# A change to a kernel

A Trainium2 kernel in raw Bass. Each change is traced through the code before it is run; then its result is given, and at the end why.

## The inputs

From the reference program:

~~~python
kernel_name = 'mk_adj_resnorm_d4_adj_r2_5634e0'
~~~

The reference program's inputs, by name, type and shape:

~~~text
x: float32 [32, 256, 128]
adj: int32 [32, 256, 256]
L0_gnn_W: float32 [128, 128]
L0_gnn_a_src: float32 [128]
L0_gnn_a_dst: float32 [128]
L1_gnn_W: float32 [128, 128]
L1_gnn_a: float32 [256]
L2_gnn_a0: float32 [128, 1]
L2_gnn_a1: float32 [128, 1]
L2_gnn_a2: float32 [128, 1]
L2_gnn_a3: float32 [128, 1]
L2_gnn_bias: float32 [128]
L3_gnn_adj: float32 [1]
L3_gnn_weight: float32 [4, 128, 128]
L3_gnn_bias: float32 [128]
~~~

## The kernel

This version passes the check below.

~~~python
from contextlib import ExitStack
import concourse.bass as bass
from concourse import mybir
P = 128
SLOPE = 0.2
EPS = 1e-5
ALU = mybir.AluOpType
ACT = mybir.ActivationFunctionType
AX = mybir.AxisListType
F32 = mybir.dt.float32
BF16 = mybir.dt.bfloat16
F16 = mybir.dt.float16
BIG = 1e30
UP = 4096.0
LOGIT_CAP = 24.0
TINY = 1e-30
I32 = mybir.dt.int32
GEN_PE = ["adjT"]
for _l in "01":
    GEN_PE += [n + _l for n in ("xT", "h", "dst", "pT", "out")]
GEN_PE += ["xT2"] + [f"score{r}" for r in range(4)] + ["out2", "xT3", "xw", "out3"]
GEN_ACT = ["adjT"]
for _l in "01":
    GEN_ACT += [n + _l for n in ("xT", "h", "sum", "exp", "pT")]
GEN_ACT += ["xT2"]
for _r in "0123":
    GEN_ACT += ["score" + _r, "sigmoid" + _r]
GEN_ACT += ["xT3", "xw"]
LN_STEPS = ["res", "stats", "aggr", "var", "norm"]
GEN_DVE = ["adj", "edge", "none0", "none1"]
for _l in "01":
    GEN_DVE += [n + _l for n in ("leaky", "keep", "mask", "max", "negmax", "rinv")] + [n + _l for n in LN_STEPS]
GEN_DVE += ["xTa"]
for _r in "0123":
    GEN_DVE += ["leaky2" + _r, "pick" + _r] + (["sum" + _r] if _r != "0" else [])
GEN_DVE += ["add2"] + [n + "2" for n in LN_STEPS] + ["rel3", "add3"] + [n + "3" for n in LN_STEPS]
GEN_POOL = [f"pow{l}" for l in range(4)]
def done(steps, g, name):
    return g * len(steps) + steps.index(name) + 1
U = 8
H = U // 2
FAST_PE = ["maskT"] + [n + l for l in "01" for n in ("xT", "h", "spread", "out")] + ["xT2", "score", "out2", "agg", "out3"]
FAST_ACT = ["maskT"] + [n + l for l in "01" for n in ("xT", "h", "grow", "factors", "scale", "norm")]
FAST_ACT += ["xT2", "xTa", "sigmoid", "norm2", "high", "agg", "norm3"]
FAST_LN = ["res", "stats", "aggr", "var", "center"]
FAST_DVE = ["raw", "mask", "off"] + [n + l for l in "01" for n in ["dmax", "shift", "weight", "rsum", "rinv"] + FAST_LN]
FAST_DVE += ["alpha"] + [n + "2" for n in FAST_LN] + ["low"] + [n + "3" for n in FAST_LN]
FAST_POOL = ["odd", "odd_sq", "odds", "pow0", "pow1", "bias2", "pow2", "bias3", "pow3"]
WHOLE = tuple(n + l for n in ("factors", "shift", "rsum", "rinv", "var", "center", "pow") for l in "0123")
PAIRS = [((0, 0), None)]
for _l in range(4):
    PAIRS += [((_l, 1), (_l, 0)), ((_l + 1, 0) if _l < 3 else None, (_l, 1))]
def total(steps):
    return sum(1 if n in WHOLE else H for n in steps)
def at(steps, t, name, u):
    before = total(steps[:steps.index(name)])
    return t * total(steps) + before + (0 if name in WHOLE else u % H) + 1
def res_gnn_kernel(nc, x, adj, W0, a_src0, a_dst0, W1, a1, a2_0, a2_1, a2_2, a2_3, bias2, adj3, W3, bias3, out):
    B, N, D = x.shape
    NB = N // P
    R = W3.shape[0]
    assert D == P and NB == 2 and R == 4
    HC = D + 2
    x_blocks = x.rearrange("g (b p) d -> g p b d", p=P)
    out_blocks = out.rearrange("g (b p) d -> g p b d", p=P)
    adj_blocks = adj.rearrange("g (b p) n -> g p b n", p=P)
    with ExitStack() as ctx:
        def sb(name, shape, dt=F32):
            return ctx.enter_context(nc.sbuf_tensor(name, shape, dt))
        def bank(name, shape, dt=F32):
            return ctx.enter_context(nc.psum_tensor(name, shape, dt))
        def sem(name):
            return ctx.enter_context(nc.semaphore(name))
        zero = sb("zero", [P, P])
        ident = sb("ident", [P, P])
        ident_bf = sb("ident_bf", [P, P], BF16)
        minus_half = sb("minus_half", [P, H, NB])
        w_nat = sb("w_nat", [P, 2, D])
        a_col = sb("a_col", [P, 2, 2])
        a_rep = sb("a_rep", [P, 2, 2, P])
        w_ext = sb("w_ext", [P, 2, HC])
        wd_rep = sb("wd_rep", [P, 2, P])
        a2 = sb("a2", [P, 4])
        w3 = sb("w3", [P, R, D])
        bias = sb("bias", [P, 2, NB, D])
        banks = bank("banks", [P, 8, 512])
        ps = [banks[:, u, :] for u in range(U)]
        ps_adjT = banks[:, 0, 0:NB * N // 2].bitcast(BF16).rearrange("p (b n) -> p b n", b=NB)
        ps_xT = banks[:, 1, :]
        ps_h = banks[:, 2, :]
        ps_d = banks[:, 3, :]
        ps_p = banks[:, 4, :].rearrange("p (b n) -> p b n", b=NB)
        ps_o = banks[:, 5, :].rearrange("p (b n) -> p b n", n=D)
        ps_xw = banks[:, 6:8, :]
        def each(name, shape, dt=F32):
            return [sb(f"{name}_{u}", shape, dt) for u in range(U)]
        wait_carrier = sb("wait_carrier", [P, 1])
        ws_rep = sb("ws_rep", [P, 2, P])
        big_ident = sb("big_ident", [P, P], BF16)
        x_in = each("x_in", [P, NB, D])
        adj_in = each("adj_in", [P, NB, N], I32)
        raw = each("raw", [P, NB, N], BF16)
        mask = each("mask", [P, NB, N], BF16)
        maskT = each("maskT", [P, NB, N], BF16)
        off = each("off", [P, NB, N], BF16)
        xs = each("xs", [P, NB, D])
        x_out = each("x_out", [P, NB, D])
        xb = each("xb", [P, NB, D])
        fxT = each("fxT", [P, N])
        fxTa = each("fxTa", [P, N])
        fh_all = sb("fh_all", [P, U, NB, HC + 2])
        fh = [fh_all[:, u, :, :] for u in range(U)]
        vals = each("vals", [P, NB, D + 1])
        dmax = sb("dmax", [P, U])
        dmax8 = sb("dmax8", [P, U])
        shift = sb("shift", [P, U, NB])
        fac = sb("fac", [P, 2, U, NB])
        grow = each("grow", [P, N])
        wgt_all = sb("wgt_all", [P, U, NB, N])
        wgt = [wgt_all[:, u, :, :] for u in range(U)]
        sg_all = sb("sg_all", [P, U, 2, NB, N])
        sg = [sg_all[:, u, :, :, :] for u in range(U)]
        odd = [sg[u][:, 0, :, :] for u in range(U)]
        odd_sq = [sg[u][:, 1, :, :] for u in range(U)]
        hi = each("hi", [P, NB, D], F16)
        lo = each("lo", [P, NB, D], F16)
        aggT = fxT
        frow = sb("frow", [P, U, NB])
        finv = sb("finv", [P, U, NB])
        fmv = sb("fmv", [P, U, NB, 2])
        fcenter = sb("fcenter", [P, U, NB])
        fvar = sb("fvar", [P, U, NB])
        frstd = sb("frstd", [P, U, NB])
        fres = each("fres", [P, NB, D])
        fstats = each("fstats", [P, NB, 6])
        xg = xs[0]
        adj_i = adj_in[0]
        adj_bf = raw[0]
        adjT = maskT[0]
        xT = fxT[0]
        h = fh[0][:, :, 0:HC]
        pages = sg_all[:, :, :, :, :].rearrange("p u k b n -> p (u k) b n")
        none = pages[:, 0:2, :, :]
        rel = pages[:, 2:6, :, :]
        e, em, pr, prT, sig, pick, edge = (pages[:, 6 + k, :, :] for k in range(7))
        xw = pages[:, 13:15, :, :].rearrange("p k b n -> p k (b n)")
        xTa = wgt_all[:, 0:2, :, :].rearrange("p k b n -> p (k b) n")
        res = fres[0]
        mx = sb("mx", [P, NB])
        neg_mx = sb("neg_mx", [P, NB])
        row_sum = sb("row_sum", [P, NB])
        row_inv = sb("row_inv", [P, NB])
        stats = sb("stats", [P, NB, 6])
        mv = sb("mv", [P, NB, 2])
        var_eps = sb("var_eps", [P, NB])
        rstd = sb("rstd", [P, NB])
        odd_sum = sb("odd_sum", [P, 2, NB, N])
        logit_max = sb("logit_max", [P, 2, H, NB, 2])
        logit_min = sb("logit_min", [P, 2, H, NB, 2])
        row_min = sb("row_min", [P, 2, H, NB])
        bad = sb("bad", [P, 9])
        ones_col = sb("ones_col", [P, 1])
        redo_f = sb("redo_f", [1, 1])
        redo_i = sb("redo_i", [1, 1], I32)
        weights_in = sem("weights_in")
        fast_adj_in = [sem(f"fast_adj_in_{u}") for u in range(U)]
        fast_x_in = [sem(f"fast_x_in_{u}") for u in range(U)]
        fast_pe = [sem(f"fast_pe_{k}") for k in range(2)]
        fast_act = [sem(f"fast_act_{k}") for k in range(2)]
        fast_dve = [sem(f"fast_dve_{k}") for k in range(2)]
        fast_pool = [sem(f"fast_pool_{k}") for k in range(2)]
        fast_stored = [sem(f"fast_stored_{k}") for k in range(2)]
        met_set = sem("met_set")
        bad_step = sem("bad_step")
        bad_summed = sem("bad_summed")
        redo_set = sem("redo_set")
        zero_set = sem("zero_set")
        ident_set = sem("ident_set")
        ident_bf_set = sem("ident_bf_set")
        a_rep_set = sem("a_rep_set")
        wT_made = sem("wT_made")
        w_ext_set = sem("w_ext_set")
        gen_in = sem("gen_in")
        gen_pe = sem("gen_pe")
        gen_act = sem("gen_act")
        gen_dve = sem("gen_dve")
        gen_pool = sem("gen_pool")
        gen_out = sem("gen_out")
        loads = [
            (w_nat[:, 0, :], W0), (w_nat[:, 1, :], W1),
            (a_col[:, 0, 0:1], a_src0.rearrange("(p a) -> p a", a=1)),
            (a_col[:, 0, 1:2], a_dst0.rearrange("(p a) -> p a", a=1)),
            (a_col[:, 1, 0:1], a1[0:D].rearrange("(p a) -> p a", a=1)),
            (a_col[:, 1, 1:2], a1[D:2 * D].rearrange("(p a) -> p a", a=1)),
            (a2[:, 0:1], a2_0), (a2[:, 1:2], a2_1), (a2[:, 2:3], a2_2), (a2[:, 3:4], a2_3),
            (w3[:, :, :], W3.rearrange("r d o -> d r o")),
        ]
        for k, bb in ((0, bias2), (1, bias3)):
            for b in range(NB):
                loads.append((bias[:, k, b, :], bb.rearrange("(a d) -> a d", a=1).to_broadcast([P, D])))
        WEIGHTS = 16 * (len(loads) - U)
        T = B // U
        block = ctx.enter_context(nc.Block())
        @block.sync
        def _(sp):
            for n, (dst, src) in enumerate(loads):
                sp.dma_start(dst, src).then_inc(weights_in if n < len(loads) - U else fast_stored[n % 2], 16)
            def fast_load_adj(t, u):
                sp.dma_start(adj_in[u][:, :, :], adj_blocks[t * U + u]).then_inc(fast_adj_in[u], 16)
            def fast_load_x(t, u):
                sp.dma_start(x_in[u][:, :, :], x_blocks[t * U + u]).then_inc(fast_x_in[u], 16)
            def fast_store(t, u):
                sp.wait_ge(fast_act[u // H], at(FAST_ACT, t, "norm3", u))
                sp.dma_start(out_blocks[t * U + u], x_out[u][:, :, :]).then_inc(fast_stored[u // H], 16)
            for u in range(U):
                fast_load_adj(0, u)
                fast_load_x(0, u)
            with sp.Fori(0, T - 1) as t:
                for u in range(U):
                    sp.wait_ge(fast_dve[u // H], at(FAST_DVE, t, "raw", u))
                    fast_load_adj(t + 1, u)
                for u in range(U):
                    sp.wait_ge(fast_dve[u // H], at(FAST_DVE, t, "res0", u))
                    fast_load_x(t + 1, u)
                for u in range(U):
                    fast_store(t, u)
            for u in range(U):
                fast_store(T - 1, u)
            for k in range(2):
                sp.wait_ge(fast_stored[k], 16 * H * (T + 1))
            sp.wait_ge(redo_set, 1)
            with sp.If(sp.value_load(redo_i[0:1, 0:1], min_val=0, max_val=1)):
                def load(g):
                    sp.dma_start(xg[:, :, :], x_blocks[g]).then_inc(gen_in, 16)
                    sp.dma_start(adj_i[:, :, :], adj_blocks[g]).then_inc(gen_in, 16)
                def store(g):
                    sp.wait_ge(gen_dve, done(GEN_DVE, g, "norm3"))
                    sp.dma_start(out_blocks[g], xg[:, :, :]).then_inc(gen_out, 16)
                load(0)
                with sp.Fori(0, B - 1) as g:
                    store(g)
                    sp.wait_ge(gen_out, g * 16 + 16)
                    load(g + 1)
                store(B - 1)
                sp.wait_ge(gen_out, B * 16)
        @block.gpsimd
        def _(pool):
            nc.gpsimd.memset(zero[:, :], 0.0).then_inc(zero_set, 1)
            nc.gpsimd.memset(minus_half[:, :, :], -0.5).then_inc(ident_set, 1)
            pool.wait_ge(zero_set, 1)
            nc.gpsimd.affine_select(out=ident[:, :], in_=zero[:, :], compare_op=ALU.not_equal, fill=1.0,
                                    base=0, pattern=[[-1, P]], channel_multiplier=1).then_inc(ident_set, 1)
            nc.gpsimd.memset(odd_sum[:, :, :, :], 0.0).then_inc(ident_set, 1)
            pool.wait_ge(ident_set, 3)
            with pool.Fori(0, T) as t:
                for k in range(2):
                    team = range(k * H, (k + 1) * H)
                    for u in team:
                        pool.wait_ge(fast_dve[k], at(FAST_DVE, t, "mask", u))
                        nc.gpsimd.tensor_tensor(odd[u], raw[u][:, :, :], mask[u][:, :, :], ALU.subtract).then_inc(fast_pool[k], 1)
                    for u in team:
                        pool.wait_ge(fast_pool[k], at(FAST_POOL, t, "odd", u))
                        nc.gpsimd.tensor_tensor(odd_sq[u], odd[u], odd[u], ALU.mult).then_inc(fast_pool[k], 1)
                    for u in team:
                        pool.wait_ge(fast_pool[k], at(FAST_POOL, t, "odds", u) - (1 if u % H else H))
                        nc.gpsimd.tensor_tensor(odd_sum[:, k, :, :], odd_sum[:, k, :, :], odd_sq[u], ALU.add).then_inc(fast_pool[k], 1)
                for before, after in PAIRS:
                    if before and before[0] >= 2:
                        l, k = before
                        for u in range(k * H, (k + 1) * H):
                            pool.wait_ge(fast_act[k], at(FAST_ACT, t, f"norm{l - 1}", u))
                            nc.gpsimd.tensor_tensor(xb[u][:, :, :], xs[u][:, :, :], bias[:, l - 2, :, :], ALU.add).then_inc(fast_pool[k], 1)
                    if after:
                        l, k = after
                        pool.wait_ge(fast_dve[k], at(FAST_DVE, t, f"var{l}", k * H))
                        nc.gpsimd.tensor_tensor(frstd[:, k * H:(k + 1) * H, :], fvar[:, k * H:(k + 1) * H, :], minus_half[:, :, :],
                                                ALU.pow).then_inc(fast_pool[k], 1)
            pool.wait_ge(redo_set, 1)
            with pool.If(pool.value_load(redo_i[0:1, 0:1], min_val=0, max_val=1)):
                with pool.Fori(0, B) as g:
                    for l in range(4):
                        pool.wait_ge(gen_dve, done(GEN_DVE, g, f"var{l}"))
                        nc.gpsimd.tensor_tensor(rstd[:, :], var_eps[:, :], minus_half[:, 0, :], ALU.pow).then_inc(gen_pool, 1)
        @block.scalar
        def _(act):
            act.wait_ge(met_set, 3 + U)
            with act.Fori(0, T) as t:
                def masks(k):
                    for u in range(k * H, (k + 1) * H):
                        act.wait_ge(fast_pe[k], at(FAST_PE, t, "maskT", u))
                        nc.scalar.copy(maskT[u][:, :, :], ps[u][:, 0:N].bitcast(BF16).rearrange("p (b n) -> p b n", b=NB)).then_inc(fast_act[k], 1)
                def copy_xT(l, k):
                    for u in range(k * H, (k + 1) * H):
                        act.wait_ge(fast_pe[k], at(FAST_PE, t, f"xT{l}", u))
                        nc.scalar.copy(fxT[u][:, :], ps[u][:, 0:N]).then_inc(fast_act[k], 1)
                def attention_in(l, k):
                    copy_xT(l, k)
                    for u in range(k * H, (k + 1) * H):
                        act.wait_ge(fast_pe[k], at(FAST_PE, t, f"h{l}", u))
                        nc.scalar.copy(fh[u][:, :, 1:1 + HC], ps[u][:, 0:NB * HC].rearrange("p (b c) -> p b c", b=NB)).then_inc(fast_act[k], 1)
                def attention(l, k):
                    team = range(k * H, (k + 1) * H)
                    half = slice(k * H, (k + 1) * H)
                    for u in team:
                        act.wait_ge(fast_pe[k], at(FAST_PE, t, f"spread{l}", u))
                        act.wait_ge(fast_dve[k], at(FAST_DVE, t, f"shift{l}", u))
                        nc.scalar.activation(grow[u][:, :], ps[u][:, 0:N], ACT.Exp, bias=dmax8[:, u:u + 1], scale=1 - SLOPE).then_inc(fast_act[k], 1)
                    nc.scalar.activation(fac[:, 0, half, :], shift[:, half, :], ACT.Exp)
                    nc.scalar.activation(fac[:, 1, half, :], shift[:, half, :], ACT.Exp, scale=SLOPE - 1).then_inc(fast_act[k], 1)
                    for u in team:
                        act.wait_ge(fast_act[k], at(FAST_ACT, t, f"factors{l}", u))
                        for c in range(NB):
                            last = nc.scalar.activation(vals[u][:, c, :], fh[u][:, c, 0:D + 1], ACT.Copy, scale=fac[:, 0, u, c:c + 1])
                        last.then_inc(fast_act[k], 1)
                def scores_in(k):
                    copy_xT(2, k)
                    for u in range(k * H, (k + 1) * H):
                        nc.scalar.activation(fxTa[u][:, :], ps[u][:, 0:N], ACT.Copy, scale=a2[:, 0:1]).then_inc(fast_act[k], 1)
                def scores(k):
                    for u in range(k * H, (k + 1) * H):
                        act.wait_ge(fast_pe[k], at(FAST_PE, t, "score", u))
                        for n, slope in enumerate((1.0, SLOPE)):
                            last = nc.scalar.activation(sg[u][:, n, :, :], ps[u].rearrange("p (b n) -> p b n", b=NB), ACT.Sigmoid, scale=slope)
                        last.then_inc(fast_act[k], 1)
                def relation_in(k):
                    for u in range(k * H, (k + 1) * H):
                        act.wait_ge(fast_act[k], at(FAST_ACT, t, "norm2", u))
                        nc.scalar.activation(hi[u][:, :, :], xs[u][:, :, :], ACT.Copy, scale=UP).then_inc(fast_act[k], 1)
                def relation(k):
                    for u in range(k * H, (k + 1) * H):
                        act.wait_ge(fast_pe[k], at(FAST_PE, t, "agg", u))
                        nc.scalar.activation(aggT[u][:, :], ps[u][:, 0:N], ACT.Copy, scale=1 / UP).then_inc(fast_act[k], 1)
                def normalize(l, k):
                    dst = x_out if l == 3 else xs
                    for u in range(k * H, (k + 1) * H):
                        act.wait_ge(fast_dve[k], at(FAST_DVE, t, f"center{l}", u))
                        if l == 3:
                            act.wait_ge(fast_stored[k], t * (16 * H) + 16 * H)
                        for b in range(NB):
                            last = nc.scalar.activation(dst[u][:, b, :], fres[u][:, b, :], ACT.Identity, bias=fcenter[:, u, b:b + 1],
                                                        scale=frstd[:, u, b:b + 1])
                        last.then_inc(fast_act[k], 1)
                for k in range(2):
                    masks(k)
                for before, after in PAIRS:
                    if before:
                        l, k = before
                        if l < 2:
                            attention_in(l, k)
                        elif l == 2:
                            scores_in(k)
                        else:
                            relation_in(k)
                    if after and not (before and before[0] == 3):
                        normalize(*after)
                    if before:
                        l, k = before
                        if l < 2:
                            attention(l, k)
                        elif l == 2:
                            scores(k)
                        else:
                            relation(k)
                    if after and before and before[0] == 3:
                        normalize(*after)
            act.wait_ge(redo_set, 1)
            with act.If(act.value_load(redo_i[0:1, 0:1], min_val=0, max_val=1)):
                with act.Fori(0, B) as g:
                    act.wait_ge(gen_pe, done(GEN_PE, g, "adjT"))
                    nc.scalar.copy(adjT[:, :, :], ps_adjT[:, :, :]).then_inc(gen_act, 1)
                    for l in range(2):
                        act.wait_ge(gen_pe, done(GEN_PE, g, f"xT{l}"))
                        nc.scalar.copy(xT[:, :], ps_xT[:, 0:N]).then_inc(gen_act, 1)
                        act.wait_ge(gen_pe, done(GEN_PE, g, f"h{l}"))
                        nc.scalar.copy(h[:, :, :], ps_h[:, 0:NB * HC].rearrange("p (b c) -> p b c", b=NB)).then_inc(gen_act, 1)
                        act.wait_ge(gen_pe, done(GEN_PE, g, f"dst{l}"))
                        act.wait_ge(gen_act, done(GEN_ACT, g, f"h{l}"))
                        for b in range(NB):
                            last = nc.scalar.activation(e[:, b, :], ps_d[:, 0:N], ACT.Identity, bias=h[:, b, D:D + 1])
                        last.then_inc(gen_act, 1)
                        act.wait_ge(gen_dve, done(GEN_DVE, g, f"negmax{l}"))
                        for b in range(NB):
                            last = nc.scalar.activation(pr[:, b, :], em[:, b, :], ACT.Exp, bias=neg_mx[:, b:b + 1],
                                                        accum_out=row_sum[:, b:b + 1])
                        last.then_inc(gen_act, 1)
                        act.wait_ge(gen_pe, done(GEN_PE, g, f"pT{l}"))
                        nc.scalar.copy(prT[:, :, :], ps_p[:, :, :]).then_inc(gen_act, 1)
                    act.wait_ge(gen_pe, done(GEN_PE, g, "xT2"))
                    nc.scalar.copy(xT[:, :], ps_xT[:, 0:N]).then_inc(gen_act, 1)
                    for r in range(R):
                        act.wait_ge(gen_pe, done(GEN_PE, g, f"score{r}"))
                        nc.scalar.copy(e[:, :, :], ps_p[:, :, :]).then_inc(gen_act, 1)
                        act.wait_ge(gen_dve, done(GEN_DVE, g, f"leaky2{r}"))
                        if r:
                            act.wait_ge(gen_dve, done(GEN_DVE, g, f"pick{r - 1}"))
                        nc.scalar.activation(sig[:, :, :], em[:, :, :], ACT.Sigmoid).then_inc(gen_act, 1)
                    act.wait_ge(gen_pe, done(GEN_PE, g, "xT3"))
                    nc.scalar.copy(xT[:, :], ps_xT[:, 0:N]).then_inc(gen_act, 1)
                    act.wait_ge(gen_pe, done(GEN_PE, g, "xw"))
                    for b in range(NB):
                        last = nc.scalar.copy(xw[:, b, :], ps_xw[:, b, :])
                    last.then_inc(gen_act, 1)
        @block.vector
        def _(dve):
            dve.wait_ge(ident_set, 2)
            nc.vector.tensor_copy(ident_bf[:, :], ident[:, :]).then_inc(ident_bf_set, 1)
            nc.vector.tensor_scalar(big_ident[:, :], ident[:, :], BIG, None, ALU.mult).then_inc(ident_bf_set, 1)
            nc.vector.memset(ones_col[:, :], 1.0).then_inc(ident_bf_set, 1)
            nc.vector.memset(logit_max[:, :, :, :, :], 0.0).then_inc(met_set, 1)
            nc.vector.memset(logit_min[:, :, :, :, :], 0.0).then_inc(met_set, 1)
            nc.vector.memset(row_min[:, :, :, :], 1.0).then_inc(met_set, 1)
            for u in range(U):
                nc.vector.memset(fh[u][:, :, 0:1], 1.0).then_inc(met_set, 1)
            dve.wait_ge(met_set, 3 + U)
            dve.wait_ge(weights_in, WEIGHTS)
            for k in range(2):
                dve.wait_ge(fast_stored[k], 16 * H)
            for l in range(2):
                for k in range(2):
                    nc.vector.tensor_scalar(a_rep[:, l, k, :], zero[:, :], a_col[:, l, k:k + 1], None, ALU.add).then_inc(a_rep_set, 1)
            for l in range(2):
                dve.wait_ge(wT_made, l + 1)
                nc.vector.tensor_copy(w_ext[:, l, :], ps_h[:, 0:HC])
                nc.vector.tensor_copy(ws_rep[:, l, :], ps_h[:, 256:256 + P])
                nc.vector.tensor_copy(wd_rep[:, l, :], ps_h[:, 384:384 + P]).then_inc(w_ext_set, 1)
            with dve.Fori(0, T) as t:
                def masks(k):
                    team = range(k * H, (k + 1) * H)
                    for u in team:
                        dve.wait_ge(fast_adj_in[u], t * 16 + 16)
                        nc.vector.tensor_copy(raw[u][:, :, :], adj_in[u][:, :, :]).then_inc(fast_dve[k], 1)
                    for u in team:
                        dve.wait_ge(fast_dve[k], at(FAST_DVE, t, "raw", u))
                        nc.vector.tensor_scalar(mask[u][:, :, :], raw[u][:, :, :], 0.0, None, ALU.not_equal).then_inc(fast_dve[k], 1)
                    for u in team:
                        dve.wait_ge(fast_act[k], at(FAST_ACT, t, "maskT", u))
                        nc.vector.tensor_scalar(off[u][:, :, :], maskT[u][:, :, :], -1.0, None, ALU.add).then_inc(fast_dve[k], 1)
                def largest(l, k):
                    for u in range(k * H, (k + 1) * H):
                        dve.wait_ge(fast_pe[k], at(FAST_PE, t, f"spread{l}", u))
                        nc.vector.tensor_reduce(dmax[:, u:u + 1], ps[u][:, N:2 * N], AX.X, ALU.max).then_inc(fast_dve[k], 1)
                def shifts(l, k):
                    team = range(k * H, (k + 1) * H)
                    half = slice(k * H, (k + 1) * H)
                    parts = fh_all[:, half, :, D + 1:D + 3]
                    dve.wait_ge(fast_act[k], at(FAST_ACT, t, f"h{l}", team[-1]))
                    nc.vector.tensor_tensor(logit_max[:, k, :, :, :], logit_max[:, k, :, :, :], parts, ALU.max)
                    nc.vector.tensor_tensor(logit_min[:, k, :, :, :], logit_min[:, k, :, :, :], parts, ALU.min)
                    dve.wait_ge(fast_dve[k], at(FAST_DVE, t, f"dmax{l}", team[-1]))
                    nc.vector.tensor_tensor(shift[:, half, :], fh_all[:, half, :, D + 2],
                                            dmax[:, half].rearrange("p (u a) -> p u a", a=1).to_broadcast([P, H, NB]), ALU.subtract)
                    nc.vector.tensor_scalar(dmax8[:, half], dmax[:, half], 1 - SLOPE, None, ALU.mult).then_inc(fast_dve[k], 1)
                def weights(l, k):
                    for u in range(k * H, (k + 1) * H):
                        dve.wait_ge(fast_act[k], at(FAST_ACT, t, f"factors{l}", u))
                        for c in range(NB):
                            last = nc.vector.scalar_tensor_tensor(out=wgt[u][:, c, :], in0=grow[u][:, :], scalar=fac[:, 1, u, c:c + 1],
                                                                  in1=maskT[u][:, c, :], op0=ALU.max, op1=ALU.mult)
                        last.then_inc(fast_dve[k], 1)
                def alpha(k):
                    for u in range(k * H, (k + 1) * H):
                        dve.wait_ge(fast_act[k], at(FAST_ACT, t, "sigmoid", u))
                        nc.vector.tensor_tensor(wgt[u][:, :, :], sg[u][:, 0, :, :], sg[u][:, 1, :, :], ALU.max).then_inc(fast_dve[k], 1)
                def low_part(k):
                    for u in range(k * H, (k + 1) * H):
                        dve.wait_ge(fast_act[k], at(FAST_ACT, t, "high", u))
                        nc.vector.scalar_tensor_tensor(out=lo[u][:, :, :], in0=xs[u][:, :, :], scalar=UP, in1=hi[u][:, :, :],
                                                       op0=ALU.mult, op1=ALU.subtract).then_inc(fast_dve[k], 1)
                def residual(l, k):
                    team = range(k * H, (k + 1) * H)
                    half = slice(k * H, (k + 1) * H)
                    if l >= 2:
                        for u in team:
                            dve.wait_ge(fast_pool[k], at(FAST_POOL, t, f"bias{l}", u))
                            dve.wait_ge(fast_pe[k], at(FAST_PE, t, f"out{l}", u))
                            nc.vector.tensor_tensor(fres[u][:, :, :], ps[u][:, 0:NB * D].rearrange("p (b c) -> p b c", b=NB), xb[u][:, :, :],
                                                    ALU.add).then_inc(fast_dve[k], 1)
                        return
                    x_l = x_in if l == 0 else xs
                    sums = banks[:, half, 0:NB * (D + 1)].rearrange("p u (b c) -> p u b c", b=NB)
                    dve.wait_ge(fast_pe[k], at(FAST_PE, t, f"out{l}", team[-1]))
                    nc.vector.tensor_scalar(frow[:, half, :], sums[:, :, :, 0], TINY, None, ALU.max).then_inc(fast_dve[k], 1)
                    dve.wait_ge(fast_dve[k], at(FAST_DVE, t, f"rsum{l}", team[0]))
                    nc.vector.tensor_tensor(row_min[:, k, :, :], row_min[:, k, :, :], frow[:, half, :], ALU.min)
                    nc.vector.reciprocal(finv[:, half, :], frow[:, half, :]).then_inc(fast_dve[k], 1)
                    dve.wait_ge(fast_dve[k], at(FAST_DVE, t, f"rinv{l}", team[0]))
                    for u in team:
                        for b in range(NB):
                            last = nc.vector.scalar_tensor_tensor(out=fres[u][:, b, :], in0=sums[:, u - k * H, b, 1:D + 1], scalar=finv[:, u, b:b + 1],
                                                                  in1=x_l[u][:, b, :], op0=ALU.mult, op1=ALU.add)
                        last.then_inc(fast_dve[k], 1)
                def moments(l, k):
                    team = range(k * H, (k + 1) * H)
                    half = slice(k * H, (k + 1) * H)
                    for u in team:
                        dve.wait_ge(fast_dve[k], at(FAST_DVE, t, f"res{l}", u))
                        for b in range(NB):
                            last = nc.vector.bn_stats(fstats[u][:, b, :], fres[u][:, b, :])
                        last.then_inc(fast_dve[k], 1)
                    dve.wait_ge(fast_dve[k], at(FAST_DVE, t, f"stats{l}", team[-1]))
                    nc.vector.memset(wait_carrier[:, :], 0.0)
                    for u in team:
                        for b in range(NB):
                            last = nc.vector.bn_aggr(fmv[:, u, b, :], fstats[u][:, b, :])
                        last.then_inc(fast_dve[k], 1)
                    dve.wait_ge(fast_dve[k], at(FAST_DVE, t, f"aggr{l}", team[-1]))
                    nc.vector.tensor_scalar(fvar[:, half, :], fmv[:, half, :, 1], EPS, None, ALU.add).then_inc(fast_dve[k], 1)
                def centers(l, k):
                    team = range(k * H, (k + 1) * H)
                    half = slice(k * H, (k + 1) * H)
                    dve.wait_ge(fast_pool[k], at(FAST_POOL, t, f"pow{l}", team[0]))
                    nc.vector.scalar_tensor_tensor(out=fcenter[:, half, :], in0=fmv[:, half, :, 0], scalar=-1.0, in1=frstd[:, half, :],
                                                   op0=ALU.mult, op1=ALU.mult).then_inc(fast_dve[k], 1)
                for k in range(2):
                    masks(k)
                for before, after in PAIRS:
                    if before and before[0] == 3:
                        low_part(before[1])
                    if after:
                        residual(*after)
                        moments(*after)
                    if before and before[0] < 2:
                        largest(*before)
                        shifts(*before)
                    if after:
                        centers(*after)
                    if before and before[0] < 2:
                        weights(*before)
                    if before and before[0] == 2:
                        alpha(before[1])
            for k in range(2):
                dve.wait_ge(fast_pool[k], T * total(FAST_POOL))
                dve.wait_ge(fast_dve[k], T * total(FAST_DVE))
            nc.vector.tensor_reduce(bad[:, 0:1], odd_sum[:, :, :, :].rearrange("p t b n -> p (t b n)"), AX.X, ALU.max)
            nc.vector.tensor_reduce(bad[:, 1:2], logit_max[:, :, :, :, :].rearrange("p t h b k -> p (t h b k)"), AX.X, ALU.max)
            nc.vector.tensor_reduce(bad[:, 7:8], logit_min[:, :, :, :, :].rearrange("p t h b k -> p (t h b k)"), AX.X, ALU.min)
            nc.vector.tensor_reduce(bad[:, 2:3], row_min[:, :, :, :].rearrange("p t h b -> p (t h b)"), AX.X, ALU.min).then_inc(bad_step, 1)
            dve.wait_ge(bad_step, 1)
            nc.vector.tensor_scalar(bad[:, 3:4], bad[:, 0:1], 0.0, None, ALU.is_gt)
            nc.vector.tensor_scalar(bad[:, 4:5], bad[:, 1:2], LOGIT_CAP, None, ALU.is_gt)
            nc.vector.tensor_scalar(bad[:, 6:7], bad[:, 7:8], -LOGIT_CAP, None, ALU.is_lt)
            nc.vector.tensor_scalar(bad[:, 5:6], bad[:, 2:3], TINY, None, ALU.is_le).then_inc(bad_step, 1)
            dve.wait_ge(bad_step, 2)
            nc.vector.tensor_reduce(bad[:, 8:9], bad[:, 3:7], AX.X, ALU.max).then_inc(bad_step, 1)
            dve.wait_ge(bad_summed, 1)
            nc.vector.tensor_scalar(redo_i[:, :], ps[0][0:1, 0:1], 0.0, None, ALU.is_gt).then_inc(redo_set, 1)
            def layernorm(g, l, before):
                dve.wait_ge(gen_dve, done(GEN_DVE, g, before))
                for b in range(NB):
                    last = nc.vector.bn_stats(stats[:, b, :], res[:, b, :])
                last.then_inc(gen_dve, 1)
                dve.wait_ge(gen_dve, done(GEN_DVE, g, f"stats{l}"))
                nc.vector.memset(wait_carrier[:, :], 0.0)
                for b in range(NB):
                    last = nc.vector.bn_aggr(mv[:, b, :], stats[:, b, :])
                last.then_inc(gen_dve, 1)
                dve.wait_ge(gen_dve, done(GEN_DVE, g, f"aggr{l}"))
                nc.vector.tensor_scalar(var_eps[:, :], mv[:, :, 1], EPS, None, ALU.add).then_inc(gen_dve, 1)
                dve.wait_ge(gen_pool, done(GEN_POOL, g, f"pow{l}"))
                for b in range(NB):
                    last = nc.vector.tensor_scalar(xg[:, b, :], res[:, b, :], mv[:, b, 0:1], rstd[:, b:b + 1],
                                                   ALU.subtract, ALU.mult)
                last.then_inc(gen_dve, 1)
            dve.wait_ge(redo_set, 1)
            with dve.If(dve.value_load(redo_i[0:1, 0:1], min_val=0, max_val=1)):
                with dve.Fori(0, B) as g:
                    dve.wait_ge(gen_in, g * 32 + 32)
                    nc.vector.tensor_copy(adj_bf[:, :, :], adj_i[:, :, :]).then_inc(gen_dve, 1)
                    dve.wait_ge(gen_dve, done(GEN_DVE, g, "adj"))
                    nc.vector.tensor_scalar(edge[:, :, :], adj_bf[:, :, :], 0.0, None, ALU.not_equal).then_inc(gen_dve, 1)
                    dve.wait_ge(gen_dve, done(GEN_DVE, g, "edge"))
                    for l, neg in ((0, 1e9), (1, 9e15)):
                        nc.vector.tensor_scalar(none[:, l, :, :], edge[:, :, :], -1.0, neg, ALU.add, ALU.mult).then_inc(gen_dve, 1)
                    for l in range(2):
                        dve.wait_ge(gen_act, done(GEN_ACT, g, f"sum{l}"))
                        nc.vector.scalar_tensor_tensor(out=em[:, :, :], in0=e[:, :, :], scalar=SLOPE, in1=e[:, :, :],
                                                       op0=ALU.mult, op1=ALU.max).then_inc(gen_dve, 1)
                        dve.wait_ge(gen_dve, done(GEN_DVE, g, f"leaky{l}"))
                        nc.vector.tensor_tensor(em[:, :, :], em[:, :, :], edge[:, :, :], ALU.mult).then_inc(gen_dve, 1)
                        dve.wait_ge(gen_dve, done(GEN_DVE, g, f"keep{l}"))
                        nc.vector.tensor_tensor(em[:, :, :], em[:, :, :], none[:, l, :, :], ALU.add).then_inc(gen_dve, 1)
                        dve.wait_ge(gen_dve, done(GEN_DVE, g, f"mask{l}"))
                        nc.vector.tensor_reduce(mx[:, :], em[:, :, :], AX.X, ALU.max).then_inc(gen_dve, 1)
                        dve.wait_ge(gen_dve, done(GEN_DVE, g, f"max{l}"))
                        nc.vector.tensor_scalar(neg_mx[:, :], mx[:, :], -1.0, None, ALU.mult).then_inc(gen_dve, 1)
                        dve.wait_ge(gen_act, done(GEN_ACT, g, f"exp{l}"))
                        nc.vector.reciprocal(row_inv[:, :], row_sum[:, :]).then_inc(gen_dve, 1)
                        dve.wait_ge(gen_dve, done(GEN_DVE, g, f"rinv{l}"))
                        dve.wait_ge(gen_pe, done(GEN_PE, g, f"out{l}"))
                        for b in range(NB):
                            last = nc.vector.scalar_tensor_tensor(out=res[:, b, :], in0=ps_o[:, b, :], scalar=row_inv[:, b:b + 1],
                                                                  in1=xg[:, b, :], op0=ALU.mult, op1=ALU.add)
                        last.then_inc(gen_dve, 1)
                        layernorm(g, l, f"res{l}")
                    dve.wait_ge(gen_act, done(GEN_ACT, g, "xT2"))
                    for r in range(R):
                        last = nc.vector.tensor_scalar(xTa[:, r, :], xT[:, :], a2[:, r:r + 1], None, ALU.mult)
                    last.then_inc(gen_dve, 1)
                    for r in range(R):
                        dve.wait_ge(gen_act, done(GEN_ACT, g, f"score{r}"))
                        nc.vector.scalar_tensor_tensor(out=em[:, :, :], in0=e[:, :, :], scalar=SLOPE, in1=e[:, :, :],
                                                       op0=ALU.mult, op1=ALU.max).then_inc(gen_dve, 1)
                        dve.wait_ge(gen_act, done(GEN_ACT, g, f"sigmoid{r}"))
                        if r >= 2:
                            dve.wait_ge(gen_dve, done(GEN_DVE, g, f"sum{r - 1}"))
                        nc.vector.scalar_tensor_tensor(out=(pick if r else prT)[:, :, :], in0=adjT[:, :, :], scalar=float(r + 1),
                                                       in1=sig[:, :, :], op0=ALU.is_equal, op1=ALU.mult).then_inc(gen_dve, 1)
                        if r:
                            dve.wait_ge(gen_dve, done(GEN_DVE, g, f"pick{r}"))
                            nc.vector.tensor_tensor(prT[:, :, :], prT[:, :, :], pick[:, :, :], ALU.add).then_inc(gen_dve, 1)
                    for l in (2, 3):
                        if l == 3:
                            for r in range(R):
                                last = nc.vector.tensor_scalar(rel[:, r, :, :], adjT[:, :, :], float(r + 1), None, ALU.is_equal)
                            last.then_inc(gen_dve, 1)
                        dve.wait_ge(gen_pe, done(GEN_PE, g, f"out{l}"))
                        nc.vector.tensor_tensor(res[:, :, :], ps_o[:, 0:NB, :], xg[:, :, :], ALU.add).then_inc(gen_dve, 1)
                        dve.wait_ge(gen_dve, done(GEN_DVE, g, f"add{l}"))
                        nc.vector.tensor_tensor(res[:, :, :], res[:, :, :], bias[:, l - 2, :, :], ALU.add).then_inc(gen_dve, 1)
                        layernorm(g, l, f"res{l}")
        @block.tensor
        def _(pe):
            pe.wait_ge(ident_set, 2)
            pe.wait_ge(ident_bf_set, 3)
            pe.wait_ge(a_rep_set, 4)
            for l in range(2):
                if l:
                    pe.wait_ge(w_ext_set, l)
                nc.tensor.transpose(ps_h[:, 0:D], w_nat[:, l, :], ident[:, :])
                nc.tensor.matmul(ps_h[:, D:D + 2], w_nat[:, l, :], a_col[:, l, :], start=True, stop=True)
                nc.tensor.matmul(ps_h[:, 256:384], w_nat[:, l, :], a_rep[:, l, 0, :], start=True, stop=True)
                nc.tensor.matmul(ps_h[:, 384:512], w_nat[:, l, :], a_rep[:, l, 1, :], start=True, stop=True).then_inc(wT_made, 1)
            pe.wait_ge(w_ext_set, 2)
            with pe.Fori(0, T) as t:
                def masks(k):
                    for u in range(k * H, (k + 1) * H):
                        view = ps[u][:, 0:N].bitcast(BF16).rearrange("p (b n) -> p b n", b=NB)
                        pe.wait_ge(fast_dve[k], at(FAST_DVE, t, "mask", u))
                        for c in range(NB):
                            for b in range(NB):
                                last = nc.tensor.transpose(view[:, c, b * P:(b + 1) * P], mask[u][:, b, c * P:(c + 1) * P], ident_bf[:, :])
                        last.then_inc(fast_pe[k], 1)
                def transposes(l, k):
                    for u in range(k * H, (k + 1) * H):
                        x_l = x_in if l == 0 else xs
                        if l:
                            pe.wait_ge(fast_act[k], at(FAST_ACT, t, f"norm{l - 1}", u))
                        else:
                            pe.wait_ge(fast_x_in[u], t * 16 + 16)
                            pe.wait_ge(fast_act[k], at(FAST_ACT, t, "maskT", u))
                        for b in range(NB):
                            last = nc.tensor.transpose(ps[u][:, b * P:(b + 1) * P], x_l[u][:, b, :], ident[:, :])
                        last.then_inc(fast_pe[k], 1)
                def projections(l, k):
                    team = range(k * H, (k + 1) * H)
                    for u in team:
                        pe.wait_ge(fast_act[k], at(FAST_ACT, t, f"xT{l}", u))
                        for b in range(NB):
                            last = nc.tensor.matmul(ps[u][:, b * HC:(b + 1) * HC], fxT[u][:, b * P:(b + 1) * P], w_ext[:, l, :],
                                                    start=True, stop=True)
                        last.then_inc(fast_pe[k], 1)
                    for u in team:
                        pe.wait_ge(fast_act[k], at(FAST_ACT, t, f"h{l}", u))
                        nc.tensor.matmul(ps[u][:, 0:N], ws_rep[:, l, :], fxT[u][:, :], start=True, stop=True)
                        nc.tensor.matmul(ps[u][:, N:2 * N], wd_rep[:, l, :], fxT[u][:, :], start=True, stop=True).then_inc(fast_pe[k], 1)
                def scores(k):
                    for u in range(k * H, (k + 1) * H):
                        pe.wait_ge(fast_act[k], at(FAST_ACT, t, "xTa", u))
                        for c in range(NB):
                            nc.tensor.matmul(ps[u][:, c * N:(c + 1) * N], fxTa[u][:, c * P:(c + 1) * P], fxT[u][:, :], start=True, stop=False)
                            last = nc.tensor.matmul(ps[u][:, c * N:(c + 1) * N], big_ident[:, :], off[u][:, c, :], start=False, stop=True)
                        last.then_inc(fast_pe[k], 1)
                def relation(k):
                    for u in range(k * H, (k + 1) * H):
                        pe.wait_ge(fast_dve[k], at(FAST_DVE, t, "low", u))
                        for c in range(NB):
                            for part in (hi, lo):
                                last = nc.tensor.matmul(ps[u][:, 0:N], part[u][:, c, :], maskT[u][:, c, :],
                                                        start=c == 0 and part is hi, stop=c == NB - 1 and part is lo)
                        last.then_inc(fast_pe[k], 1)
                def outputs(l, k):
                    for u in range(k * H, (k + 1) * H):
                        if l < 2:
                            pe.wait_ge(fast_act[k], at(FAST_ACT, t, f"scale{l}", u))
                            pe.wait_ge(fast_dve[k], at(FAST_DVE, t, f"weight{l}", u))
                        elif l == 2:
                            pe.wait_ge(fast_dve[k], at(FAST_DVE, t, "alpha", u))
                        else:
                            pe.wait_ge(fast_act[k], at(FAST_ACT, t, "agg", u))
                        width = D + 1 if l < 2 else D
                        for b in range(NB):
                            if l == 3:
                                last = nc.tensor.matmul(ps[u][:, b * D:(b + 1) * D], aggT[u][:, b * P:(b + 1) * P], w3[:, 0, :], start=True, stop=True)
                                continue
                            for c in range(NB):
                                last = nc.tensor.matmul(ps[u][:, b * width:(b + 1) * width], wgt[u][:, c, b * P:(b + 1) * P],
                                                        (vals if l < 2 else xs)[u][:, c, :], start=c == 0, stop=c == NB - 1)
                        last.then_inc(fast_pe[k], 1)
                for k in range(2):
                    masks(k)
                for before, after in PAIRS:
                    if before and before[0] < 3:
                        transposes(*before)
                    if after:
                        outputs(*after)
                    if before:
                        l, k = before
                        if l < 2:
                            projections(l, k)
                        elif l == 2:
                            scores(k)
                        else:
                            relation(k)
            pe.wait_ge(bad_step, 3)
            nc.tensor.matmul(ps[0][0:1, 0:1], bad[:, 8:9], ones_col[:, :], start=True, stop=True).then_inc(bad_summed, 1)
            def transpose_x(g, l):
                if l:
                    pe.wait_ge(gen_dve, done(GEN_DVE, g, f"norm{l - 1}"))
                for b in range(NB):
                    last = nc.tensor.transpose(ps_xT[:, b * P:(b + 1) * P], xg[:, b, :], ident[:, :])
                last.then_inc(gen_pe, 1)
                pe.wait_ge(gen_act, done(GEN_ACT, g, f"xT{l}"))
            def aggregate(values):
                for b in range(NB):
                    for c in range(NB):
                        last = nc.tensor.matmul(ps_o[:, b, :], prT[:, c, b * P:(b + 1) * P], values[:, c, 0:D],
                                                start=c == 0, stop=c == NB - 1)
                last.then_inc(gen_pe, 1)
            pe.wait_ge(redo_set, 1)
            with pe.If(pe.value_load(redo_i[0:1, 0:1], min_val=0, max_val=1)):
                with pe.Fori(0, B) as g:
                    pe.wait_ge(gen_in, g * 32 + 32)
                    pe.wait_ge(gen_dve, done(GEN_DVE, g, "adj"))
                    for c in range(NB):
                        for b in range(NB):
                            last = nc.tensor.transpose(ps_adjT[:, c, b * P:(b + 1) * P], adj_bf[:, b, c * P:(c + 1) * P], ident_bf[:, :])
                    last.then_inc(gen_pe, 1)
                    for l in range(2):
                        transpose_x(g, l)
                        for b in range(NB):
                            last = nc.tensor.matmul(ps_h[:, b * HC:(b + 1) * HC], xT[:, b * P:(b + 1) * P], w_ext[:, l, :],
                                                    start=True, stop=True)
                        last.then_inc(gen_pe, 1)
                        nc.tensor.matmul(ps_d[:, 0:N], wd_rep[:, l, :], xT[:, :], start=True, stop=True).then_inc(gen_pe, 1)
                        pe.wait_ge(gen_act, done(GEN_ACT, g, f"exp{l}"))
                        for c in range(NB):
                            for b in range(NB):
                                last = nc.tensor.transpose(ps_p[:, c, b * P:(b + 1) * P], pr[:, b, c * P:(c + 1) * P], ident[:, :])
                        last.then_inc(gen_pe, 1)
                        pe.wait_ge(gen_act, done(GEN_ACT, g, f"pT{l}"))
                        aggregate(h)
                    transpose_x(g, 2)
                    pe.wait_ge(gen_dve, done(GEN_DVE, g, "xTa"))
                    for r in range(R):
                        if r:
                            pe.wait_ge(gen_act, done(GEN_ACT, g, f"score{r - 1}"))
                        for c in range(NB):
                            last = nc.tensor.matmul(ps_p[:, c, :], xTa[:, r, c * P:(c + 1) * P], xT[:, :], start=True, stop=True)
                        last.then_inc(gen_pe, 1)
                    pe.wait_ge(gen_dve, done(GEN_DVE, g, "sum3"))
                    aggregate(xg)
                    transpose_x(g, 3)
                    for b in range(NB):
                        last = nc.tensor.matmul(ps_xw[:, b, :], xT[:, b * P:(b + 1) * P], w3[:, :, :].rearrange("p r d -> p (r d)"),
                                                start=True, stop=True)
                    last.then_inc(gen_pe, 1)
                    pe.wait_ge(gen_act, done(GEN_ACT, g, "xw"))
                    pe.wait_ge(gen_dve, done(GEN_DVE, g, "rel3"))
                    for b in range(NB):
                        for r in range(R):
                            for c in range(NB):
                                last = nc.tensor.matmul(ps_o[:, b, :], rel[:, r, c, b * P:(b + 1) * P], xw[:, c, r * D:(r + 1) * D],
                                                        start=r == 0 and c == 0, stop=r == R - 1 and c == NB - 1)
                    last.then_inc(gen_pe, 1)
_INS = ["x", "adj", "L0_gnn_W", "L0_gnn_a_src", "L0_gnn_a_dst", "L1_gnn_W", "L1_gnn_a", "L2_gnn_a0", "L2_gnn_a1",
        "L2_gnn_a2", "L2_gnn_a3", "L2_gnn_bias", "L3_gnn_adj", "L3_gnn_weight", "L3_gnn_bias"]
def kernel(**inputs):
    import numpy as np
    import concourse.bacc as bacc
    from concourse.bass_utils import run_bass_kernel_spmd
    nc = bacc.Bacc("TRN2", target_bir_lowering=False, num_devices=1)
    arrays, args = {}, []
    for name in _INS:
        a = np.ascontiguousarray(inputs[name])
        arrays[f"in_{name}"] = a
        args.append(nc.dram_tensor(f"in_{name}", a.shape, mybir.dt.from_np(a.dtype), kind="ExternalInput").ap())
    shape = np.shape(inputs["x"])
    args.append(nc.dram_tensor("out", shape, F32, kind="ExternalOutput").ap())
    res_gnn_kernel(nc, *args)
    r = run_bass_kernel_spmd(nc, [arrays], core_ids=[0])
    return r.results[0]["out"]
~~~

## The check

Each version is built for the chip and then run in the instruction-level simulator with its race detector on. The run must end, and the outputs must be finite and agree with the reference within bounds. A version can fail by a data race, a semaphore race, a deadlock, NaN or inf, wrong values, a read of memory that it has not written, or a refusal by the build. The simulator fills memory that was never written with NaN and refuses most reads of bytes that still belong to an earlier tile. The race detector takes semaphore waits and drains, with what follows from them, as order. Queue order serves between TensorE's matmuls and transposes, except in the row-tile case below; on another engine it does not order a compute instruction's write after an earlier compute instruction's read, whatever the distance. It also counts as data races, when nothing orders them, two engines on one PSUM bank and 32-partition quadrant, reads included; two matmuls from different row tiles of one tiling mode into one bank and quadrant; and two Pool instructions in which different Q7 cores both read or both write the same 16 partitions, the cores being counted from each operand's start partition. A wait on an engine's compute instruction covers its earlier compute instructions. Most reads of SBUF or PSUM bytes last written under another tensor's name are refused, padding included.

## Change 1, to the kernel above

~~~diff
--- before.py
+++ after.py
@@ -39,8 +39,8 @@
     return g * len(steps) + steps.index(name) + 1
 U = 8
 H = U // 2
-FAST_PE = ["maskT"] + [n + l for l in "01" for n in ("xT", "h", "spread", "out")] + ["xT2", "score", "out2", "agg", "out3"]
-FAST_ACT = ["maskT"] + [n + l for l in "01" for n in ("xT", "h", "grow", "factors", "scale", "norm")]
+FAST_PE = ["maskT"] + [n + l for l in "01" for n in ("xT", "h", "spread_d", "spread_s", "out")] + ["xT2", "score", "out2", "agg", "out3"]
+FAST_ACT = ["maskT"] + [n + l for l in "01" for n in ("xT", "h", "factors", "grow", "scale", "norm")]
 FAST_ACT += ["xT2", "xTa", "sigmoid", "norm2", "high", "agg", "norm3"]
 FAST_LN = ["res", "stats", "aggr", "var", "center"]
 FAST_DVE = ["raw", "mask", "off"] + [n + l for l in "01" for n in ["dmax", "shift", "weight", "rsum", "rinv"] + FAST_LN]
@@ -301,12 +301,12 @@
                 def attention(l, k):
                     team = range(k * H, (k + 1) * H)
                     half = slice(k * H, (k + 1) * H)
-                    for u in team:
-                        act.wait_ge(fast_pe[k], at(FAST_PE, t, f"spread{l}", u))
-                        act.wait_ge(fast_dve[k], at(FAST_DVE, t, f"shift{l}", u))
-                        nc.scalar.activation(grow[u][:, :], ps[u][:, 0:N], ACT.Exp, bias=dmax8[:, u:u + 1], scale=1 - SLOPE).then_inc(fast_act[k], 1)
+                    act.wait_ge(fast_dve[k], at(FAST_DVE, t, f"shift{l}", team[0]))
                     nc.scalar.activation(fac[:, 0, half, :], shift[:, half, :], ACT.Exp)
                     nc.scalar.activation(fac[:, 1, half, :], shift[:, half, :], ACT.Exp, scale=SLOPE - 1).then_inc(fast_act[k], 1)
+                    for u in team:
+                        act.wait_ge(fast_pe[k], at(FAST_PE, t, f"spread_s{l}", u))
+                        nc.scalar.activation(grow[u][:, :], ps[u][:, 0:N], ACT.Exp, bias=dmax8[:, u:u + 1], scale=1 - SLOPE).then_inc(fast_act[k], 1)
                     for u in team:
                         act.wait_ge(fast_act[k], at(FAST_ACT, t, f"factors{l}", u))
                         for c in range(NB):
@@ -437,7 +437,7 @@
                         nc.vector.tensor_scalar(off[u][:, :, :], maskT[u][:, :, :], -1.0, None, ALU.add).then_inc(fast_dve[k], 1)
                 def largest(l, k):
                     for u in range(k * H, (k + 1) * H):
-                        dve.wait_ge(fast_pe[k], at(FAST_PE, t, f"spread{l}", u))
+                        dve.wait_ge(fast_pe[k], at(FAST_PE, t, f"spread_d{l}", u))
                         nc.vector.tensor_reduce(dmax[:, u:u + 1], ps[u][:, N:2 * N], AX.X, ALU.max).then_inc(fast_dve[k], 1)
                 def shifts(l, k):
                     team = range(k * H, (k + 1) * H)
@@ -661,8 +661,10 @@
                         last.then_inc(fast_pe[k], 1)
                     for u in team:
                         pe.wait_ge(fast_act[k], at(FAST_ACT, t, f"h{l}", u))
-                        nc.tensor.matmul(ps[u][:, 0:N], ws_rep[:, l, :], fxT[u][:, :], start=True, stop=True)
                         nc.tensor.matmul(ps[u][:, N:2 * N], wd_rep[:, l, :], fxT[u][:, :], start=True, stop=True).then_inc(fast_pe[k], 1)
+                    for u in team:
+                        pe.wait_ge(fast_dve[k], at(FAST_DVE, t, f"dmax{l}", u))
+                        nc.tensor.matmul(ps[u][:, 0:N], ws_rep[:, l, :], fxT[u][:, :], start=True, stop=True).then_inc(fast_pe[k], 1)
                 def scores(k):
                     for u in range(k * H, (k + 1) * H):
                         pe.wait_ge(fast_act[k], at(FAST_ACT, t, "xTa", u))
~~~

### Trace

1. The hunks in order.
   - Step lists: `spread` in FAST_PE becomes `spread_d`, `spread_s` for each l; in FAST_ACT `factors` moves ahead of `grow`. This alters the targets on `fast_pe[k]` and `fast_act[k]`.
   - `attention` (ScalarE): one wait on `shift`, then the two `fac` exponentials, then the `grow` loop waiting on `spread_s`. It touches `fac`, `shift`, `grow[u]`, `dmax8`, `ps[u][:, 0:N]`.
   - `largest` (VectorE): waits on `spread_d` instead of `spread`; reads `ps[u][:, N:2N]`.
   - `projections` (TensorE): the `wd_rep` matmul comes first with its own increment; a second loop waits on `dmax` and issues the `ws_rep` matmul with an increment. Bank u.

2. Counts. H=4. FAST_PE at t=0: maskT 1..4, xT0 5..8, h0 9..12, spread_d0 13..16, spread_s0 17..20, out0 21..24. Its total is 4+2·20+20=64. The code increments once per u for each of these, in that order within one team, so code and list agree. FAST_ACT: maskT 1..4, xT0 5..8, h0 9..12, factors0 13 (it is in WHOLE), grow0 14..17, scale0 18..21, norm0 22..25. The total is 4+42+28=74, the same as before. The second `fac` activation carries one increment and comes before the four `grow` increments, so the emitted order matches. At t=1 the base adds 64 and 74, and at t=T-1 it adds (T-1) times these. No other line names the old `spread0`; the `steps.index` lookups all resolve.

3. Can the new `dmax` wait on TensorE close a cycle? First pair, (0,0)/None: TensorE issues spread_d0 for u=0..3 (13..16). VectorE has no `after`, so it goes from masks to `largest`, waits 13..16 and raises `fast_dve[0]` from 12 to 13..16. TensorE waits on those values and issues spread_s0. Middle pair, before (1,0), after (0,1): VectorE runs `residual(0,1)` first, which waits for out0 of team 1. TensorE issues `outputs(0,1)` before `projections(1,0)`, so out0 does not depend on the new wait. `moments` needs VectorE only, and pow comes in `centers`, after `largest`. Before (2,0), after (1,1) has no projections. ScalarE's `normalize(after)` waits on center, which needs pow, which needs var; none of them needs spread_s. No cycle is present.

4. Is bank u safe across the split? spread_d writes `ps[u]` after the wait on h{l}, u, so ScalarE's copy out of that bank is finished. VectorE reads N:2N after spread_d u. spread_s u waits on dmax u, so TensorE does not write that bank while VectorE reads it. ScalarE reads 0:N after spread_s u, which itself follows dmax u, so VectorE and ScalarE do not meet in the bank. The PSUM page of the Trainium skill says that collisions count per bank and quadrant; every pair on one bank here is ordered.

5. Accumulate flags: the ws_rep matmul with `start=True` clears the bits of bank u but not its data, as the same page states. The spread_d group is already closed and read, and no later matmul adds onto it. Values are unaffected.

6. The out matmul overwrites bank u after scale{l}, u. Value 18 for u=0 is above all four grow increments (14..17), and a wait on an engine's compute instruction covers its earlier compute instructions. The grow reads of PSUM are therefore closed before out.

7. ScalarE operands: `dmax8` and `shift` are written ahead of the shift increment (17 on `fast_dve[0]`). The hoisted wait with team[0] yields the same 17 for every u, since `shift0` is in WHOLE. `grow` needs `dmax8`, and the wait stands earlier on the same engine. Overwriting `fac[:, 1]` in layer 1 is preceded by the shift1 wait, which covers VectorE's layer-0 weights. Nothing is open on that side.

8. Who reads what the reordering moved? Scale waits on factors and reads `fac[:, 0]` and `fh`; 13 covers both exponentials. The other reader is in `weights`: `dve.wait_ge(fast_act[k], at(FAST_ACT, t, f"factors{l}", u))` followed by `in0=grow[u][:, :], scalar=fac[:, 1, u, c:c + 1]`. This line is outside the diff. Does its wait still cover `grow[u]`? In the old list grow0 was 13..16 and factors0 was 17, so waiting for 17 covered all four grows. In the new list factors0 is 13, while grow of u=0 is 14 and of u=3 is 17. The wait passes as soon as the second `fac` activation finishes, before any grow has incremented.

9. Does some other wait order it? On the first pair at t=0, VectorE runs `largest(0,0)`, `shifts(0,0)`, then `weights(0,0)`. Its waits are spread_d, act h0 (12), dmax0 (16), and then act 13. None names spread_s or grow. With `after` present, `centers` waits on pow of the other team, which depends on var and not on this team's grow. Nothing after factors reaches VectorE. ScalarE's `grow[u]` write and VectorE's `grow[u]` read are unordered for all u, both layers, both teams, every t.

10. Timing on the first trip: ScalarE reaches 13, checks spread_s and starts a 256-column exponential for u=0, while VectorE is released at 13 to read `grow[0]`, which has never been written at t=0. For u=1..3 there is no further hold either, because at() gives 13 for each. The values read could also be uninitialised, but the missing edge exists on every schedule. On later trips `grow[u]` would hold the preceding layer's values.

11. Weighing: the counts, bank ordering and progress of the new TensorE loop hold. The certain fault is the unordered `grow[u]` pair, a write by ScalarE against a read by VectorE. A read of unwritten bytes, or NaN, is a possible consequence of the same pair. With the race detector on, the forecast is a report of a data race in SBUF on `grow_0` or a sibling.

Verdict before the run: it fails with a data race (chance of passing: 3 in 100).

### Result

The version failed with a data race.

~~~text
RaceCondition: Single-core race (core 0)
READ(grow_0) without proper synchronization with prior op WRITE(grow_0) which is Activation instruction #19, but this READ is only synchronized with Activation instructions through #18.
Prior Instruction I-647 : ACT Activation wait:S[fast_pe_0]>=R[Activation_tmp_644] out=[dt.float32@grow_0_set:[[256, 128], [1, 256]]] in=[dt.float32@banks_set:[[4096, 128], [1, 256]], dt.float32@dmax8_set:[[8, 128], [1, 1]], 0.8, 0] func=ActivationFunctionType.Exp  update:S[fast_act_0]++1
Current Instruction I-1324 : DVE TensorScalarPtr wait:S[fast_act_0]>=R[DVE_tmp_1321] out=[dt.float32@wgt_all_set:[[4096, 128], [1, 256]]] in=[dt.float32@grow_0_set:[[256, 128], [1, 256]], dt.float32@fac_set+16:[[32, 128], [1, 1]], dt.bfloat16@maskT_0_set:[[512, 128], [1, 256]]] op0=AluOpType.max reverse0=False op1=AluOpType.mult reverse1=False apply_transpose=False is_tensor_scalar_addr=False is_scalar_tensor_tensor=True is_tensor_tensor_scan=False negate_second_output=False 
~~~

## Trying a fix

Step 8 found this fault. I-647, Activation instruction #19, writes `grow_0`. I-1324 is the `weights` read, taking `fac_set+16` as scalar; its synchronization reaches only through #18, because it waits on `factors`. The repair makes it wait on `grow` for the same u.

~~~diff
--- before.py
+++ after.py
@@ -453,5 +453,5 @@
                 def weights(l, k):
                     for u in range(k * H, (k + 1) * H):
-                        dve.wait_ge(fast_act[k], at(FAST_ACT, t, f"factors{l}", u))
+                        dve.wait_ge(fast_act[k], at(FAST_ACT, t, f"grow{l}", u))
                         for c in range(NB):
                             last = nc.vector.scalar_tensor_tensor(out=wgt[u][:, c, :], in0=grow[u][:, :], scalar=fac[:, 1, u, c:c + 1],
~~~

At t=0, layer 0, the targets become 14..17, each after its own `grow[u]` write and above 13, so `fac` stays covered. No count changes. The new risk is a cycle: `grow` needs `spread_s`, which needs `dmax`, and VectorE issues `largest` and `centers` before `weights`, so none closes. Later writes of `grow[u]` follow a `shift` wait that covers this read. A hidden second fault is the small remaining doubt. Chance of passing: 95 in 100.

The patched version passed the check.

The pass confirms that the wait on `grow{l}` supplies the missing order, with the change's new TensorE and ScalarE order kept; the patched version was not run on a chip. It cures the fault with a wait per u and adds no more order than needed. It gives up only the overlap of `weights` with the `grow` exponential of the same u, which was the race itself.

## Why change 1 failed

The deciding rule comes from the check's text: a wait on an engine's compute instruction covers its earlier compute instructions, not later ones. Before the change the `grow` loop stood ahead of `factors`, so one wait covered both buffers.

A chip is open to the same fault. The Trainium skill's architecture page says that engines synchronize only through semaphores and that unsynced access to the same memory is a real hazard; wrong weights there are likely, though not run.

The trace in hindsight. The forecast was right. Step 8 decided it; steps 9 and 10 found no other ordering wait.

Step 3 is false in "none of them needs spread_s". Center of the `after` team depends on its res, hence on its out matmul, which waits on scale; scale follows grow, and grow waits on `spread_s`. For the same reason "so out0 does not depend on the new wait" is false as worded: out0 of team 1 needs that team's `spread_s0`, which stands behind its own `dmax0` wait, and only the wait in `projections(1,0)` is not needed. That `spread_s` belongs to the `after` team and is issued one pair earlier, so the conclusion of no cycle stands.

The recounted totals, 64 and 74, hold. The patched version keeps the new TensorE order and the `dmax` wait, so its pass settles for the check that they bring no deadlock or PSUM bank race. No step rested on left-out lines.

To carry over. When a change reorders increments on one engine, recount every consumer's wait in the other engines: a wait that covered two buffers because its step came last may cover only one after the move.
